# A change to a kernel

A Trainium2 kernel in raw Bass. Each change is traced through the code before it is run; then its result is given, and at the end why.

## The inputs

From the reference program:

~~~python
kernel_name = 'mk_adj_ffn_d2_adj_r2_13e86f'
~~~

The reference program's inputs, by name, type and shape:

~~~text
x: float32 [128, 128, 128]
adj: int32 [128, 128]
L0_gnn_W: float32 [128, 128]
L0_gnn_a: float32 [256, 1]
L0_ffn_gamma: float32 [128]
L0_ffn_beta: float32 [128]
L0_ffn_Wr: float32 [128, 8]
L0_ffn_br: float32 [8]
L0_ffn_W1: float32 [8, 128, 256]
L0_ffn_b1: float32 [8, 256]
L0_ffn_W2: float32 [8, 256, 128]
L0_ffn_b2: float32 [8, 128]
L1_gnn_W: float32 [128, 128]
L1_gnn_a: float32 [256, 1]
L1_ffn_router_w: float32 [32, 128]
L1_ffn_router_b: float32 [32]
L1_ffn_W1: float32 [32, 128, 32]
L1_ffn_b1: float32 [32, 32]
L1_ffn_W2: float32 [32, 32, 128]
L1_ffn_b2: float32 [32, 128]
~~~

## The kernel

This version passes the check below. Parts that the changes do not touch are left out, as marked.

~~~python
from contextlib import ExitStack
import concourse.bass as bass
from concourse import mybir
F32 = mybir.dt.float32
BF16 = mybir.dt.bfloat16
I32 = mybir.dt.int32
U32 = mybir.dt.uint32
ALU = mybir.AluOpType
ACT = mybir.ActivationFunctionType
AX = mybir.AxisListType
P = 128
NGRAPH = 128
G = 4
T = G * P
NG = NGRAPH // G
NTOK = NGRAPH * P
E0, H0 = 8, 256
E1, H1 = 32, 32
EPS = 1e-5
SLOPE = (0.2, 0.01)
MASKED = -(2.0 ** 100)
REGION = NTOK + 2 * P
NB = (E0 * (E0 - 1) // 2, E1)
NTILE = (NTOK // P + NB[0] - 1, NTOK // P)
SINGLE = NTILE[1] // 4
QUADS = SINGLE + E1 // 2 // 4
SECOND = {i: i - 2 for i in range(3, QUADS + 2)}
SECOND[1] = 0
DUMMY = (NB[0] // 2 * REGION, NTOK + NB[1] // 2 * REGION)
FILLS = (NB[0], NB[1] // 2)
KD = 2 * H1 + 2
ROW = 132
WLO, WHI, RS, ID = 128, 129, 130, 131
RA = ROW
NOWHERE = 1 << 20
EW = H0 + 2
PW = 2 * EW
VW = H1 + 1 + P
XW = P + 1
TWOS = [(t, 2) for t in range(0, NTILE[0] - 1, 2)] + [(t, 1) for t in range(NTILE[0] // 2 * 2, NTILE[0])]
OF_TILE = [(j, t - a) for j, (a, k) in enumerate(TWOS) for t in range(a, a + k)]
NX, NS, ND = 7, 10, 4
APART = 6
def first_of_two(n):
    return 0 if n % NS < (n - APART) % NS else 1
BATCH = [[(2 * b, 2) for b in range(NG // 2)] for l in range(2)]
ORDER = [(l * NG + g, k) for l in range(2) for g, k in BATCH[l]]
OF_GROUP = {g + d: b for b, (g, k) in enumerate(ORDER) for d in range(k)}
LAST = {g + k - 1: b for b, (g, k) in enumerate(ORDER)}
EARLY = 8
SNAP = 6
def parts(b):
    g, k = ORDER[b]
    i = g % NG + k - 1 + 6
    if k < 4:
        return i, i, i, i + 1
    return (i, i + 1, i + 2, i + 3) if i < NG - 1 else (i, i + 1, i + 1, i + 2)
PART = [[{parts(b)[p]: b for b in range(len(ORDER)) if ORDER[b][0] // NG == l} for p in range(4)] for l in range(2)]
RB = 4 * G
LOGITS = (T - G * E0, T - G * E1)
def program(nc, x, adj, W_0, a_0, gamma, beta, Wr, br, W1_0, b1_0, W2_0, b2_0,
            W_1, a_1, rw, rb, W1_1, b1_1, W2_1, b2_1, out):
    with ExitStack() as ctx:
        def sb(name, shape, dt=F32):
            return ctx.enter_context(nc.sbuf_tensor(name, shape, dt))
        sems = {}
        def sem(name):
            if name not in sems:
                sems[name] = ctx.enter_context(nc.semaphore(name))
            return sems[name]
        def after(eng, name, n, per=1, k=None):
            if n >= 0:
                eng.wait_ge(sem(name), per * n + (per if k is None else k))
        bank = [ctx.enter_context(nc.psum_tensor(f"bank{i}", [P, T], F32)) for i in range(8)]
        TP, XP, HB, SM = bank[0], bank[1], bank[4], bank[7]
        SB, AB = bank[2:4], bank[5:7]
        xs0 = nc.dram_tensor("xs0", [DUMMY[0] + P, ROW], F32, kind="Internal").ap()
        xs1 = nc.dram_tensor("xs1", [DUMMY[1] + P, ROW], F32, kind="Internal").ap()
        xs = (xs0, xs1)
        x2d = nc.dram_tensor("x2d", [NTOK, XW], F32, kind="Internal").ap()
        wpd = nc.dram_tensor("wpd", [NB[0] * P, PW], F32, kind="Internal").ap()
# ... lines 82 to 133 left out
        shift = sb("shift", [P, E1 // 2, 2])
        pad = sb("pad", [P, ROW])
        xb = [sb(f"xb{s}", [P, G, XW]) for s in range(NX)]
        xs_ = sb("xs_", [P, G, P])
# ... lines 138 to 194 left out
        fillf = sb("fillf", [P, E1])
        filli = [sb(f"filli{l}", [P, FILLS[l]], I32) for l in range(2)]
        tabf = [sb("tabf0", [P, 4, 2]), sb("tabf1", [P, 2, 1])]
        tab = [sb("tab0", [8, P], I32), sb("tab1", [2, P], I32)]
        look = sb("look", [P, 4, NB[0]])
        found = sb("found", [P, 4, EARLY, NB[0]])
        snapi = sb("snapi", [P, NB[0]], I32)
        fulls = sb("fulls", [P, NB[0]], I32)
# ... lines 203 to 206 left out
        skip = sb("skip", [P, NB[0]])
        ge8 = sb("ge8", [P, EARLY, NB[0]])
        gc8 = sb("gc8", [P, EARLY, NB[0]])
        bk8 = sb("bk8", [P, EARLY])
        st8 = sb("st8", [P, EARLY])
        off8 = sb("off8", [P, EARLY])
        tabf8 = sb("tabf8", [P, 4, EARLY])
        tab8 = sb("tab8", [P, 4, EARLY], I32)
        nt = sb("nt", [P, E1 // 2, 2])
        at = sb("at", [P, E1 // 2, 2])
# ... lines 217 to 224 left out
        with ExitStack() as early:
            def raw(name, shape, dt=F32):
                return early.enter_context(nc.sbuf_tensor(name, shape, dt))
            adj_i = raw("adj_i", [P, P], I32)
            adj_f = raw("adj_f", [P, P])
            arow = raw("arow", [P, 2, 2, P])
            wprod = raw("wprod", [P, 2, 2, P])
            w1raw = raw("w1raw", [P, E0 * H0])
            w1g = raw("w1g", [P, E0 * H0])
            b2raw = raw("b2raw", [P, E0 * P])
            v1raw = raw("v1raw", [P, E1 * H1])
        NXI, NW, NO = 20, 6, 14
        with ExitStack() as first_mixture:
            def fm(name, shape):
                return first_mixture.enter_context(nc.sbuf_tensor(name, shape, F32))
            xi = [fm(f"xi{s}", [P, ROW]) for s in range(NXI)]
            wt = [fm(f"wt{s}", [P, PW]) for s in range(NW)]
            xn = [fm(f"xn{s}", [P, P]) for s in range(2)]
            xnT = [fm(f"xnT{s}", [P, P]) for s in range(2)]
            hT = [fm(f"hT{s}", [P, 4, P]) for s in range(2)]
            xr = [fm(f"xr{s}", [P, P]) for s in range(3)]
            ya = [fm(f"ya{s}", [P, P]) for s in range(2)]
            ob = fm("ob", [P, NO, XW])
            st2 = [fm(f"st2_{s}", [P, 6]) for s in range(2)]
            mv2 = [fm(f"mv2_{s}", [P, 2, 2]) for s in range(2)]
            ve2 = fm("ve2", [P, 2])
        TX = [bank[0][:, 0:P], bank[1][:, 0:P]]
        HID = [bank[2][:, :].rearrange("p (j s) -> p j s", j=4), bank[3][:, :].rearrange("p (j s) -> p j s", j=4)]
        YB = [bank[4][:, 0:2 * P], bank[5][:, 0:2 * P]]
        NXQ, NOQ, NVQ = 12, 8, 5
        xq = [sb(f"xq{s}", [P, G, ROW]) for s in range(NXQ)]
        xnq = sb("xnq", [P, G, P])
        xnqT = sb("xnqT", [P, T])
        vq = [sb(f"vq{s}", [P, G, H1 + 1]) for s in range(NVQ)]
        oq = [sb(f"oq{s}", [P, G, P]) for s in range(NOQ)]
        TQ, HQ, YQ = bank[0], bank[1:3], bank[3:5]
        def numbers(engine, ap, top):
            return nc.values_load_multi_w_load_instructions(
                ap, engines=[engine], min_val=0, max_val=top,
                skip_runtime_bounds_check_because="the table is made from counts of rows")[1]
        def column(engine, l, k, t, top):
            n = min(8, NTILE[l] - t)
            if l == 0 and t < EARLY:
                return numbers(engine, tab8[0:1, k, t:t + n], top)
            t = t - EARLY if l == 0 else t
            k = 2 * k + t // P if l == 0 else k
            return numbers(engine, tab[l][k:k + 1, t % P:t % P + n], top)
        def rows_out(t):
            j = OF_TILE[t][0]
            return sem(f"x2_out{j % 8}"), 16 * sum(TWOS[a][1] for a in range(j % 8, j + 1, 8))
        vflat = vt[:, :, :].rearrange("p e c -> p (e c)")
        def g4(t):
            return t[:, :].rearrange("p (g f) -> p g f", g=G)
        block = ctx.enter_context(nc.Block())
        @block.sync
        def _(sp):
            def const(name, dst_, src):
                sp.dma_start(dst_, src).then_inc(sem(name), 16)
            def load(n):
                l, g = divmod(n, NG)
                after(sp, "x1", n - NX)
                sp.dma_start(xb[n % NX][:, :, 0:(P, XW)[l]], xg[l][g]).then_inc(sem(f"x_in{n % NX}"), 16)
            def fills(l, half):
                sp.wait_ge(sem("fill_row"), l + 1)
                for r in numbers(mybir.EngineType.SP, filli[l][0:1, 0:(16, 8)[l]], DUMMY[l] - P):
                    sp.dma_start(xs[l][bass.ds(r, P), :], pad[:, :]).then_inc(sem(f"filled{l}"), 16)
            def scattered(l):
                for s in range(NS):
                    uses = sum(1 for n in range((l + 1) * NG) if n % NS == s)
                    sp.wait_ge(sem(f"scattered{s}"), 16 * G * uses)
                sp.wait_ge(sem(f"filled{l}"), 16 * (FILLS[l] + 1))
            load(0)
            const("graph_in", wraw[0][:, 0:P], W_0)
            const("graph_in", wraw[1][:, 0:P], W_1)
            for l, a in enumerate((a_0, a_1)):
                const("graph_in", arow[:, l, :, :], a.rearrange("(o k f) u -> o k (f u)", o=1, k=2).broadcast_to([P, 2, P]))
            const("adj_in", adj_i[:, :], adj)
            load(1)
            const("route_in", gcol[:, :], gamma.rearrange("(p u) -> p u", u=1))
            const("route_in", bcol[:, :], beta.rearrange("(p u) -> p u", u=1))
            const("route_in", wr_sb[:, :], Wr)
            const("route_in", brrow[:, :], br.rearrange("(u e) -> u e", u=1).broadcast_to([P, E0]))
            const("route_in", rw_row[:, :], rw)
            const("route_in", cl[1][:, :], rb.rearrange("(u e) -> u e", u=1).broadcast_to([P, E1]))
            const("w1_in", w1raw[:, :].rearrange("p (e h) -> p e h", e=E0), W1_0.rearrange("e d h -> d e h"))
            const("w1_in", b1row[:, :], b1_0.rearrange("e (c p) -> (e c) p", c=2))
            for n in range(2, NX):
                load(n)
            for c in range(2):
                const("w2_in", w2s[:, c * E0 * P:(c + 1) * E0 * P].rearrange("p (e d) -> p e d", e=E0),
                      W2_0[:, c * P:(c + 1) * P, :].rearrange("e p d -> p e d"))
            const("b2_in", b2raw[:, :], b2_0.rearrange("(u e) d -> u (e d)", u=1).broadcast_to([P, E0 * P]))
            const("v_in", v1raw[:, :].rearrange("p (e h) -> p e h", e=E1), W1_1.rearrange("e d h -> d e h"))
            sp.wait_ge(sem("vt_zero"), 1)
            const("v2_in", vt[0:H1, :, H1 + 1:VW], W2_1.rearrange("e h d -> h e d"))
            const("v2_in", vt[H1:H1 + 1, :, H1 + 1:VW], b2_1.rearrange("(u e) d -> u e d", u=1))
            sp.dma_start(vt[0:H1, :, H1], b1_1.rearrange("e h -> h e"), allow_slow_non_contiguous=True).then_inc(sem("v2_in"), 16)
            sp.dma_start(b1d[:, :], b1_1.rearrange("(r k) h -> (k h) r", k=2), allow_slow_non_contiguous=True).then_inc(sem("meet_in"), 16)
            const("meet_in", w2d[0:2 * H1, :, :], W2_1.rearrange("(r k) h d -> (k h) r d", k=2))
            const("meet_in", w2d[2 * H1:KD, :, :], b2_1.rearrange("(r k) d -> k r d", k=2))
            sp.wait_ge(sem("pad"), 2)
            for l in range(2):
                sp.dma_start(xs[l][DUMMY[l]:DUMMY[l] + P, :], pad[:, :]).then_inc(sem(f"filled{l}"), 16)
            pairs = [(a, b) for a in range(E0) for b in range(a + 1, E0)]
            for n in range(NX, NG):
                load(n)
                if n == NX + 1:
                    sp.wait_ge(sem("w1c"), 1)
                    sp.wait_ge(sem("spare"), 4)
                for k in range(max(2 * (n - NX - 1), 0), min(2 * (n - NX - 1) + 2, len(pairs))):
                    for h in range(2):
                        sp.dma_start(wpd[k * P:(k + 1) * P, h * EW:(h + 1) * EW],
                                     w1c[:, pairs[k][h], :]).then_inc(sem("wpd"), 16)
            def rows_in(t):
                sp.dma_start(xi[t % NXI][:, :], xs0[bass.ds(row[t % 8], P), :]).then_inc(sem(f"tile_in{t % NXI}"), 16)
            def weights_in(t):
                after(sp, "gelu", t - NW)
                sp.dma_start(wt[t % NW][:, :], wpd[bass.ds(wrow[t % 8], P), :]).then_inc(sem(f"wt_in{t % NW}"), 16)
            sp.wait_ge(sem("wpd"), 16 * 2 * len(pairs))
            sp.wait_ge(sem("table"), 1)
            for s in range(NS):
                sp.wait_ge(sem(f"scattered{s}"), 16 * G * sum(1 for n in range(2 * SNAP + 2) if n % NS == s))
            row = column(mybir.EngineType.SP, 0, 0, 0, DUMMY[0])
            wrow = column(mybir.EngineType.SP, 0, 1, 0, (NB[0] - 1) * P)
            for t in range(NW):
                rows_in(t)
                weights_in(t)
            for t in range(NW, EARLY):
                rows_in(t)
            fills(0, 0)
            for t in range(NW, EARLY):
                weights_in(t)
            scattered(0)
            sp.wait_ge(sem("table"), 2)
            for t in range(EARLY, NTILE[0]):
                if t >= NXI:
                    sp.wait_ge(*rows_out(t - NXI))
                if t % 8 == 0:
                    row = column(mybir.EngineType.SP, 0, 0, t, DUMMY[0])
                    wrow = column(mybir.EngineType.SP, 0, 1, t, (NB[0] - 1) * P)
                rows_in(t)
                weights_in(t)
            for t in range(NTILE[0] - 15, NTILE[0], 2):
                sp.wait_ge(*rows_out(t))
            for n in range(NG, 2 * NG):
                load(n)
            fills(1, 0)
            scattered(1)
            sp.wait_ge(sem("table"), 3)
            for t in range(4 * QUADS):
                j, q = divmod(t, 4)
                if q == 0 and j >= NXQ:
                    sp.wait_ge(sem(f"stored{(j - NXQ) % NOQ}"), 16 * G * ((j - NXQ) // NOQ + 1))
                if t % 8 == 0:
                    if j < SINGLE:
                        row = column(mybir.EngineType.SP, 1, 0, t, DUMMY[1])
                    else:
                        row = numbers(mybir.EngineType.SP, meeti[0:1, t - NTILE[1]:t - NTILE[1] + 8], DUMMY[1])
                sp.dma_start(xq[j % NXQ][:, q, :], xs1[bass.ds(row[t % 8], P), :]).then_inc(sem(f"tile_in{j % NXQ}"), 16)
            for s in range(NOQ):
                uses = sum(1 for j in range(QUADS) if j % NOQ == s)
                sp.wait_ge(sem(f"stored{s}"), 16 * G * uses)
        @block.gpsimd
        def _(pool):
            pool.memset(ident[:, :], 0.0).then_inc(sem("zeroed"), 1)
            pool.wait_ge(sem("zeroed"), 1)
            pool.affine_select(out=ident[:, :], in_=ident[:, :], compare_op=ALU.not_equal, fill=1.0, base=0,
                               pattern=[[-1, P]], channel_multiplier=1).then_inc(sem("ident"), 1)
            pool.memset(neghalf[:, :], -0.5)
            for h in range(2):
                pool.memset(eps[:, h, h * G:(h + 1) * G], EPS)
                pool.memset(eps[:, h, (1 - h) * G:(2 - h) * G], EPS * EPS / (1.0 + EPS))
            pool.memset(eps1[:, :], EPS).then_inc(sem("eps"), 1)
            def spreads(l, i):
                n = l * NG + i
                enters, leaves = l == 0 and i + 1 < NG, i >= 5
                h = first_of_two(n + 1)
                after(pool, "moments", n + 1)
                if enters:
                    after(pool, "xn_g", n + 1 - NS)
                if leaves:
                    m = n - 5
                    s = m % NS
                    if m >= NS:
                        pool.wait_ge(sem(f"scattered{s}"), 16 * G * (m // NS))
                after(pool, "rstd", n)
                own = slice(0, 2 * G) if enters and leaves else slice(h * G, (h + 1) * G) if enters else slice((1 - h) * G, (2 - h) * G)
                e = eps[:, h, own] if l == 0 else eps1[:, :]
                v = var[:, own] if l == 0 else mv[:, :, 1]
                pool.tensor_tensor(ve[:, own], v, e, ALU.add).then_inc(sem("var_eps"), 1)
                after(pool, "var_eps", n + 1)
                if enters and leaves:
                    low, high = sorted([(n + 1) % NS, s])
                    column_ = [RA, RS] if low != s else [RS, RA]
                    (whole, half, row) = staged[:, low:high + 1:high - low, :, RS].ap
                    lower = staged[:, low, :, column_[0]]
                    to = bass.AP(tensor=lower.tensor, offset=lower.offset,
                                 ap=[list(whole), [half[0] + column_[1] - column_[0], 2], list(row)])
                    pool.tensor_tensor(to, ve[:, :].rearrange("p (h g) -> p h g", h=2),
                                       neghalf[:, :].rearrange("p (h g) -> p h g", h=2), ALU.pow).then_inc(sem("rstd"), 1)
                else:
                    to = stag[(n + 1) % NS][:, :, RA] if enters else stag[s][:, :, RS]
                    pool.tensor_tensor(to, ve[:, own], neghalf[:, own], ALU.pow).then_inc(sem("rstd"), 1)
                if leaves:
                    pool.iota(stag[s][:, :, ID].bitcast(I32), pattern=[[P, G]], base=T * (i - 5),
                              channel_multiplier=1).then_inc(sem("ids"), 1)
            pool.wait_ge(sem("eps"), 1)
            spreads(0, -1)
            for e in range(E0):
                pool.memset(powers[:, e:e + 1], 2.0 ** (E0 - 1 - e))
            for k, (a, b) in enumerate((a, b) for a in range(E0) for b in range(a + 1, E0)):
                pool.memset(codes[:, k:k + 1], 2.0 ** (E0 - 1 - a) + 2.0 ** (E0 - 1 - b))
            pool.iota(revi[:, :], pattern=[[-1, E1]], base=E1, channel_multiplier=0)
# ... lines 438 to 442 left out
            pool.memset(onesb[:, :], 1.0).then_inc(sem("onesb"), 1)
            pool.memset(pad[:, :], 0.0).then_inc(sem("pad"), 1)
            pool.wait_ge(sem("onesb"), 1)
            pool.affine_select(out=below[:, :], in_=onesb[:, :], compare_op=ALU.is_gt, fill=0.0, base=0,
                               pattern=[[1, P]], channel_multiplier=-1)
            pool.wait_ge(sem("pad"), 1)
            pool.memset(pad[:, ID:ID + 1].bitcast(I32), NOWHERE).then_inc(sem("pad"), 1)
            pool.memset(vt[:, :, :], 0.0).then_inc(sem("vt_zero"), 1)
            def scatter(n, half):
                l, g = divmod(n, NG)
                s, b = n % NS, OF_GROUP[n]
                after(pool, "dst", b)
                after(pool, "ids", n)
                for q in (2 * half, 2 * half + 1):
                    c = (n - ORDER[b][0]) * G + q
                    pool.indirect_dma_start(out=xs[l], out_offset=bass.IndirectOffsetOnAxis(ap=dst[b % ND][:, c:c + 1], axis=0),
                                            in_=stag[s][:, q, 0:ROW], in_offset=None).then_inc(sem(f"scattered{s}"), 16)
            def graph_layer(l):
                leave = {}
                step = 0
                for g, k in BATCH[l]:
                    for d in range(k):
                        step = max(step + 1, parts(OF_GROUP[l * NG + g])[3])
                        leave[step] = g + d
                for i in range(max(leave) + 1):
                    if (0, 5)[l] <= i < NG + 5 - 2 * l:
                        spreads(l, i)
                    if l == 1 and NG + 2 <= i < NG + 4:
                        spreads(l, i + 1)
                    if l == 0 and i == 4:
                        pool.memset(side[:, :], 1.0)
                        for s in range(2):
                            pool.memset(hrT[s][0:KD, :], 1.0)
                        pool.iota(placei[:, :], pattern=[[1, P]], base=0, channel_multiplier=0).then_inc(sem("sides"), 1)
                        for k, (cut, sign, value) in enumerate(((H1, -1, -1.0), (2 * H1, -1, 1.0))):
                            pool.wait_ge(sem("sides"), 1 + k)
                            pool.affine_select(out=side[:, :], in_=side[:, :], compare_op=ALU.is_gt, fill=value, base=cut,
                                               pattern=[[0, 1]], channel_multiplier=sign).then_inc(sem("sides"), 1)
                        pool.wait_ge(sem("sides"), 3)
                        pool.affine_select(out=side[:, :], in_=side[:, :], compare_op=ALU.not_equal, fill=-1.0, base=-(2 * H1 + 1),
                                           pattern=[[0, 1]], channel_multiplier=1)
                        pool.tensor_scalar(placef[:, :], placei[:, :], 0.5, None, ALU.add).then_inc(sem("sides"), 1)
                        pool.wait_ge(sem("sides"), 4)
                        pool.tensor_tensor(place[:, :], placef[:, :], side[:, 0:1].broadcast_to([P, P]), ALU.mult).then_inc(sem("sides"), 1)
                    if l == 0 and i == 5:
                        for k, pair in enumerate((a, b) for a in range(E0) for b in range(a + 1, E0)):
                            for h in range(2):
                                last = pool.memset(look[:, 2 + h, k:k + 1], float(P * pair[h]))
                        last.then_inc(sem("sides"), 1)
                    if l == 0 and i == 3:
                        pool.wait_ge(sem("b2_in"), 16)
                        pool.tensor_scalar(b2s[:, :], b2raw[:, :], -1.0, None, ALU.add).then_inc(sem("b2_less"), 1)
                    if i in leave:
                        scatter(l * NG + leave[i], 0)
                        scatter(l * NG + leave[i], 1)
            graph_layer(0)
            def rows_leave(j, half):
                a, k = TWOS[j]
                after(pool, "x2_rstd", j)
                for t in range(a + half, min(a + half + 1, a + k)):
                    pool.indirect_dma_start(out=x2d, out_offset=bass.IndirectOffsetOnAxis(ap=xi[t % NXI][:, ID:ID + 1].bitcast(U32), axis=0),
                                            in_=ob[:, t % NO, :], in_offset=None, bounds_check=NTOK - 1,
                                            oob_is_err=False).then_inc(sem(f"x2_out{j % 8}"), 16)
# ... lines 506 to 519 left out
            for j in range(QUADS):
                after(pool, "oq", j)
                for q in range(4):
                    pool.indirect_dma_start(out=orow, out_offset=bass.IndirectOffsetOnAxis(
                        ap=xq[j % NXQ][:, q, ID:ID + 1].bitcast(U32), axis=0),
                        in_=oq[j % NOQ][:, q, :], in_offset=None, bounds_check=NTOK - 1,
                        oob_is_err=False).then_inc(sem(f"stored{j % NOQ}"), 16)
        @block.vector
        def _(dve):
            links = [0]
            def link(op):
                op.then_inc(sem("link"), 1)
                links[0] += 1
                dve.wait_ge(sem("link"), links[0])
            def settled():
                dve.wait_ge(sem("link"), links[0])
            def mark(op):
                op.then_inc(sem("link"), 1)
                links[0] += 1
                return op
            def stats(half, src):
                for q in range(G):
                    last = dve.bn_stats(st[:, half * G + q, :], src[:, q, 0:P])
                mark(last)
            def stats1(m):
                for q in range(G):
                    last = dve.bn_stats(st[:, q, :], stag[m % NS][:, q, 0:P])
                link(last)
                after(dve, "var_eps", m + APART - 1)
                for q in range(G):
                    last = dve.bn_aggr(mv[:, q, :], st[:, q, :])
                last.then_inc(sem("moments"), 1)
            def spread_parts(i):
# ... lines 553 to 555 left out
                def one():
                    settled()
                    mark(dve.tensor_tensor(dm[:, own], st[:, own, 1], st[:, own, 4], ALU.subtract))
                    mark(dve.tensor_tensor(sm[:, own], st[:, own, 2], st[:, own, 5], ALU.add))
                def two():
                    settled()
                    mark(dve.scalar_tensor_tensor(qm[:, own], dm[:, own], 0.25, dm[:, own], ALU.mult, ALU.mult))
                def three():
                    settled()
                    after(dve, "var_eps", i)
                    dve.scalar_tensor_tensor(var[:, own], sm[:, own], 1.0 / P, qm[:, own], ALU.mult, ALU.add).then_inc(sem("moments"), 1)
                return one, two, three
            dve.wait_ge(sem("x_in0"), 16)
            stats(first_of_two(0), xb[0])
# ... lines 570 to 603 left out
            def tables(part):
                if part == 1:
                    return numbers_ready()
                for s in range(2):
                    dve.memset(hqT[s][H1:H1 + 1, :], 1.0)
# ... lines 609 to 651 left out
            def residual(n):
                l = n // NG
                after(dve, "er", n)
                if n >= NS:
                    dve.wait_ge(sem(f"scattered{n % NS}"), 16 * G * (n // NS))
                to = stag[n % NS][:, :, 0:P]
                if l == 0:
                    link(dve.scalar_tensor_tensor(qq[:, :, :], ee[:, :, :], 1.0, xb[n % NX][:, :, 0:P], ALU.min, ALU.add))
                    dve.tensor_tensor(to, qq[:, :, :], rl[:, :, :], ALU.add).then_inc(sem("x1"), 1)
                else:
                    dve.tensor_tensor(to, xb[n % NX][:, :, 0:P], rl[:, :, :], ALU.add).then_inc(sem("x1"), 1)
            def scores(n):
                l = n // NG
                after(dve, "s_ps", n)
                after(dve, "exps", n - 1)
                link(dve.reduce_max(nmax[:, :], g4(SB[n % 2]), AX.X, negate=True))
                dve.scalar_tensor_tensor(nm[:, :], nmax[:, :], SLOPE[l], nmax[:, :], ALU.mult, ALU.min).then_inc(sem("nm"), 1)
            def ge3(t, k, E):
                return t[:, 0:k * G * E].rearrange("p (g e) -> p g e", e=E)
            def logits(n):
                E = (E0, E1)[n // NG]
                g, k = ORDER[OF_GROUP[n]]
                after(dve, "lg_ps", n)
                after(dve, "rstd", n + APART)
                o = (n - g) * G
                dve.tensor_tensor(ge3(lgb, k, E)[:, o:o + G, :], SM[:, LOGITS[n // NG]:LOGITS[n // NG] + G * E].rearrange("p (g e) -> p g e", g=G),
                                  stag[n % NS][:, :, RS:RS + 1].broadcast_to([P, G, E]), ALU.mult).then_inc(sem("lg"), 1)
            def wide(c, k, E):
                return c[:, 0:k * G].unsqueeze(2).broadcast_to([P, k * G, E])
            def rows(t, k, E):
                return t[:, 0:E].unsqueeze(1).broadcast_to([P, k * G, E])
            def best(src, k, E, r, m, key):
                a, c = ge3(la, k, E), ge3(lk, k, E)
                link(dve.reduce_max(m[:, 0:k * G], src, AX.X))
                link(dve.tensor_tensor(a, src, wide(m, k, E), ALU.is_ge))
                link(dve.tensor_tensor(c, a, rows(r, k, E), ALU.mult))
                link(dve.reduce_max(key[:, 0:k * G], c, AX.X))
            def first0(b, k):
                E = E0
                L = ge3(lg, k, E)
                link(dve.tensor_tensor(L, ge3(lgb, k, E), rows(cl[0], k, E), ALU.add))
                best(L, k, E, powers, ma, k1)
            def second0(b, k):
                E = E0
                L = ge3(lg, k, E)
                link(dve.tensor_tensor(ge3(la, k, E), rows(powers, k, E), wide(k1, k, E), ALU.is_equal))
                link(dve.scalar_tensor_tensor(L, ge3(la, k, E), -1e38, L, ALU.mult, ALU.add))
                best(L, k, E, powers, mb, k2)
            def pair0(b, k):
                w = k * G
                mark(dve.tensor_tensor(ka[:, 0:w], k1[:, 0:w], k2[:, 0:w], ALU.add))
                dve.tensor_tensor(sd[:, 0:w], k1[:, 0:w], k2[:, 0:w], ALU.is_gt)
                after(dve, "th", b - 1)
                mark(dve.tensor_tensor(hd[:, 0:w], ma[:, 0:w], mb[:, 0:w], ALU.subtract))
                settled()
                dve.scalar_tensor_tensor(hd[:, 0:w], sd[:, 0:w], 0.5, hd[:, 0:w], ALU.subtract, ALU.mult).then_inc(sem("hd"), 1)
                after(dve, "rank_ps", b - 1)
                dve.tensor_tensor(ge3(oh, k, NB[0]), rows(codes, k, NB[0]), wide(ka, k, NB[0]), ALU.is_equal).then_inc(sem("oh"), 1)
            def route1(b, k):
                E = E1
                link(dve.tensor_tensor(ge3(lg, k, E), ge3(lgb, k, E), rows(cl[1], k, E), ALU.add))
                best(ge3(lg, k, E), k, E, rev, ma, k1)
                after(dve, "rank_ps", b - 1)
                dve.tensor_tensor(ge3(oh, k, E), rows(rev, k, E), wide(k1, k, E), ALU.is_equal).then_inc(sem("oh"), 1)
            def places(b):
                g, k = ORDER[b]
                l, w = g // NG, k * G
                B = NB[l]
# ... lines 720 to 737 left out
                if b >= ND:
                    for m in range(ORDER[b - ND][0], sum(ORDER[b - ND])):
                        dve.wait_ge(sem(f"scattered{m % NS}"), 16 * G * (m // NS + 1))
                with nc.allow_low_precision(reason="row numbers are whole and below 2**24"):
                    dve.reduce_sum(dst[b % ND][:, 0:w], ge3(posoh, k, B), AX.X,
                                   apply_absolute_value=True).then_inc(sem("dst"), 1)
                after(dve, "base", b)
            def expert_table():
                B, R = E1, E1 // 2
# ... lines 747 to 749 left out
                n2 = cnt[:, :].rearrange("p (r k) -> p r k", k=2)
                dve.tensor_scalar(filli[1][:, :], pairs[:, :, 0], 0.0, None, ALU.add).then_inc(sem("fill_row"), 1)
                link(dve.tensor_tensor(cnt[:, :], end[:, :], flat(first[1]), ALU.subtract))
                link(dve.tensor_scalar(cnti[:, 0:R], n2[:, :, 1], 0.0, None, ALU.add))
# ... lines 754 to 781 left out
                link(dve.tensor_tensor(ge[:, 0, :], ohb[:, 0, :], flat(at), ALU.mult))
                dve.tensor_scalar(tb[:, 0:1], w, float(B), float(DUMMY[1]), ALU.is_equal, ALU.mult)
                link(dve.reduce_sum(rbs[:, 0:1], ge[:, 0, :], AX.X))
                dve.tensor_scalar(tabf[1][:, 1, :], w, B - 1.0, float(VW), ALU.min, ALU.mult)
# ... lines 786 to 789 left out
            def early_table(part):
                B, N = NB[0], EARLY
# ... lines 792 to 837 left out
            def tile_table(l):
                if l == 1:
                    return expert_table()
                B = NB[l]
                end = base[len(BATCH[0]) % 2 if l == 0 else len(ORDER) % 2][:, 0:B]
# ... lines 843 to 845 left out
                link(dve.tensor_tensor(fillf[:, 0:B], end, s, ALU.mult))
                dve.tensor_tensor(filli[l][:, 0:B], fillf[:, 0:B], sh, ALU.add).then_inc(sem("fill_row"), 1)
                link(dve.tensor_tensor(cnt[:, 0:B], end, f, ALU.subtract))
                link(dve.tensor_scalar(cnti[:, 0:B], cnt[:, 0:B], P - 1.0, None, ALU.add))
# ... lines 850 to 866 left out
                link(dve.tensor_tensor(ta[:, :], off[:, :], tabf[0][:, 1, :], ALU.mult))
                dve.tensor_scalar(tb[:, :], bk[:, :], float(B), float(DUMMY[0]), ALU.is_equal, ALU.mult)
                link(dve.scalar_tensor_tensor(tc[:, :], ta[:, :], float(P), tabf[0][:, 0, :], ALU.mult, ALU.add))
                dve.tensor_scalar(tabf[0][:, 1, :], bk[:, :], B - 1.0, float(P), ALU.min, ALU.mult)
# ... lines 871 to 873 left out
            def graph_layer(l):
                at = 0 if l == 0 else len(BATCH[0])
                for i in range(NG + 8):
# ... lines 877 to 917 left out
                    if l == 0:
                        for p, part in enumerate((first0, second0, pair0)):
                            if i in PART[0][p]:
                                b = PART[0][p][i]
# ... lines 922 to 936 left out
            def scaled(t):
                dve.wait_ge(sem(f"tile_in{t % NXI}"), 16 * (t // NXI + 1))
                after(dve, "xn_ps", t - 2)
                dve.tensor_scalar(xn[t % 2][:, :], xi[t % NXI][:, 0:P], xi[t % NXI][:, RS:RS + 1], None,
                                  ALU.mult).then_inc(sem("xn"), 1)
            experts = [[], []]
            def biased(t, h):
                if t == EARLY:
                    dve.wait_ge(sem("table"), 2)
                if t % 8 == 0:
                    experts[h] = column(mybir.EngineType.DVE, 0, 2 + h, t, (E0 - 1) * P)
                if h == 1:
                    after(dve, "biased", 2 * t)
                to, x = xr[t % 3][:, :], xi[t % NXI]
                dve.scalar_tensor_tensor(to, b2s[:, bass.ds(experts[h][t % 8], P)], x[:, (WLO, WHI)[h]:(WLO, WHI)[h] + 1],
                                         x[:, 0:P] if h == 0 else to, ALU.mult, ALU.add).then_inc(sem("biased"), 1)
            scaled(0)
# ... lines 954 to 1019 left out
        def _(act):
            act.wait_ge(sem("ident"), 1)
            act.activation(identb[:, :], ident[:, :], ACT.Copy).then_inc(sem("identb"), 1)
            def spare(k):
                after(act, "spare_ps", k)
                if k < 4:
                    act.activation(w1c[:, 2 * k:2 * k + 2, 0:H0], TP[:, :].rearrange("p (e h) -> p e h", e=2),
                                   ACT.Copy).then_inc(sem("spare"), 1)
                else:
                    act.wait_ge(sem("v2_in"), 16 * 3)
                    act.activation(vt[:, (k - 4) * 16:(k - 3) * 16, 0:H1], TP[:, :].rearrange("p (e h) -> p e h", e=16),
                                   ACT.Copy).then_inc(sem("spare"), 1)
            def graph_layer(l):
                for i in range(NG + 8):
                    n = l * NG + i
                    if 0 <= i - 1 < NG:
                        after(act, "tx_ps", n - 1)
                        after(act, "s_ps", n - 2)
                        act.activation(xT[:, :], TP[:, :], ACT.Copy).then_inc(sem("xT"), 1)
                    if l == 0 and i - 1 in PART[0][2]:
                        b = PART[0][2][i - 1]
                        after(act, "hd", b)
                        act.activation(th[:, 0:ORDER[b][1] * G], hd[:, 0:ORDER[b][1] * G], ACT.Tanh).then_inc(sem("th"), 1)
                    if 0 <= i - 2 < NG:
                        m = n - 2
                        after(act, "nm", m)
                        after(act, "pm", m - 1)
                        S = g4(SB[m % 2])
                        for q in range(G):
                            act.activation(p1[:, q, :], S[:, q, :], ACT.Exp, bias=nm[:, q:q + 1])
                            last = act.activation(p2[:, q, :], S[:, q, :], ACT.Exp, bias=nm[:, q:q + 1], scale=SLOPE[l])
                        last.then_inc(sem("exps"), 1)
                    if l == 0 and 2 <= i < 8:
                        spare(i - 2)
                    if 0 <= i - 4 < NG:
                        m = n - 4
                        after(act, "att_ps", m)
                        after(act, "rinv", m)
                        after(act, "x1", m - 1)
                        for q in range(G):
                            z = AB[m % 2][:, q * P:(q + 1) * P]
                            if l == 0:
                                act.activation(ee[:, q, :], z, ACT.Exp, scale=rinv[m % 3][:, q:q + 1])
                            last = act.activation(rl[:, q, :], z, ACT.Relu, scale=rinv[m % 3][:, q:q + 1])
                        last.then_inc(sem("er"), 1)
                    if 0 <= i - 5 < NG:
                        after(act, "x1_ps", n - 5)
                        after(act, "lg_ps", n - 6)
                        act.activation(x1T[:, :], XP[:, :], ACT.Copy).then_inc(sem("x1T"), 1)
                    if i < NG:
                        act.wait_ge(sem(f"x_in{n % NX}"), 16 * (n // NX + 1))
                        if l == 0:
                            after(act, "rstd", n)
                        after(act, "tx_ps", n - 1)
                        for q in range(G):
                            inverse = stag[n % NS][:, q, RA:RA + 1] if l == 0 else xb[n % NX][:, q, P:XW]
                            last = act.activation(xs_[:, q, :], xb[n % NX][:, q, 0:P], ACT.Copy, scale=inverse)
                        last.then_inc(sem("xn_g"), 1)
                    if 0 <= i - 1 < NG:
                        m = n - 1
                        after(act, "h_ps", m)
                        after(act, "att_ps", m - 3)
                        act.activation(hg[m % 3][:, :], HB[:, :], ACT.Copy).then_inc(sem("hg"), 1)
                    if 0 <= i - 2 < NG:
                        after(act, "pt_ps", n - 2)
                        after(act, "att_ps", n - 3)
                        act.activation(pt[:, :], XP[:, :], ACT.Copy).then_inc(sem("pt"), 1)
            def fills(l):
                act.wait_ge(sem("fill_row"), l + 1)
                for r in numbers(mybir.EngineType.Activation, filli[l][0:1, (16, 8)[l]:FILLS[l]], DUMMY[l] - P):
                    act.dma_start(xs[l][bass.ds(r, P), :], pad[:, :]).then_inc(sem(f"filled{l}"), 16)
            graph_layer(0)
            act.activation(warm[:, 0:1], neghalf[:, 0:1], ACT.Gelu)
            fills(0)
            for t in range(NTILE[0]):
                after(act, "l1", t)
                after(act, "l2", t - 2)
                for j in range(4):
                    c = (j // 2) * EW + H0 + j % 2
                    last = act.activation(hT[t % 2][:, j, :], HID[t % 2][:, j, :], ACT.Gelu, bias=wt[t % NW][:, c:c + 1])
                last.then_inc(sem("gelu"), 1)
            act.activation(warm[:, 0:1], neghalf[:, 0:1], ACT.Exp)
            graph_layer(1)
            for k in range(2):
                last = act.activation(w1d[:, :, k * H1:(k + 1) * H1], vt[:, :, 0:H1].rearrange("p (r k) h -> p r k h", k=2)[:, :, k, :], ACT.Copy)
            last.then_inc(sem("w1d"), 1)
            fills(1)
            act.wait_ge(sem("table"), 3)
            act.wait_ge(sem("v2_in"), 16 * 3)
            act.wait_ge(sem("meet_in"), 16 * 3)
            def copies(j):
                if j % 2 == 0:
                    expert[:] = column(mybir.EngineType.Activation, 1, 1, 4 * j, (E1 - 1) * VW)
                after(act, "hq_ps", j - NVQ)
                after(act, "hqT", j - NVQ)
                for q in range(4):
                    last = act.activation(vq[j % NVQ][:, q, :], vflat[:, bass.ds(expert[4 * (j % 2) + q], H1 + 1)], ACT.Copy)
                last.then_inc(sem("vq"), 1)
            def inner(j):
                after(act, "hq_ps", j)
                if j < SINGLE:
                    after(act, "yq", j - 2)
                elif j >= SINGLE + 2:
                    after(act, "hdT", j - 2 - SINGLE)
                else:
                    act.wait_ge(sem("sides"), 1)
                for q in range(4):
                    c = slice(q * P, (q + 1) * P)
                    if j < SINGLE:
                        last = act.activation(hqT[j % 2][0:H1, c], HQ[j % 2][0:H1, c], ACT.Relu, bias=vq[j % NVQ][0:H1, q, H1:H1 + 1])
                    else:
                        r = 4 * (j - SINGLE) + q
                        last = act.activation(hrT[j % 2][0:2 * H1, c], HQ[j % 2][0:2 * H1, c], ACT.Relu, bias=b1d[:, r:r + 1])
                last.then_inc(sem("hqT"), 1)
            expert = []
            copies(0)
            copies(1)
            for i in range(QUADS + 1):
                if 2 <= i + 1 < SINGLE:
                    copies(i + 1)
                if i < QUADS:
                    after(act, "xq_ps", i)
                    after(act, "hq_ps", i - 1)
                    act.activation(xnqT[:, :], TQ[:, :], ACT.Copy).then_inc(sem("xnqT"), 1)
                if i == 0:
                    inner(0)
                elif i > 1:
                    inner(i - 1)
        @block.tensor
        def _(pe):
            pe.wait_ge(sem("wraw"), 1)
            for l in range(2):
                last = pe.matmul(SM[:, l * (P + 2):(l + 1) * (P + 2)], cmat[:, :], wraw[l][:, :], start=(l == 0), stop=(l == 1),
                                 skip_group_check=True)
            last.then_inc(sem("wcat_ps"), 1)
            pe.wait_ge(sem("identb"), 1)
            def routing_weights(part):
                if part == 0:
                    pe.wait_ge(sem("route_in"), 16 * 6)
                    pe.transpose(SM[:, 0:E1], rw_row[:, :], ident[0:E1, 0:E1]).then_inc(sem("rwT_ps"), 1)
                    return
                pe.wait_ge(sem("gk"), 1)
                pe.wait_ge(sem("rwT"), 1)
                pe.matmul(SM[:, 0:E0], cmat[:, :], wrg[:, :], start=True, stop=False, skip_group_check=True)
                pe.matmul(SM[:, E0:E0 + E1], cmat[:, :], rwT[:, :], start=False, stop=False, skip_group_check=True)
                pe.matmul(SM[:, E0 + E1:E0 + E1 + E0], bcol[:, 0:1].broadcast_to([P, P]), wr_sb[:, :], start=False, stop=True,
                          skip_group_check=True).then_inc(sem("wrc_ps"), 1)
            def first_bias(part):
                if part == 0:
                    pe.wait_ge(sem("w1_in"), 16 * 2)
                    pe.wait_ge(sem("bdiag"), 1)
                    for k in range(E0 * 2):
                        last = pe.matmul(AB[1][0:E0 * 2, 0:P], bdiag[:, k, :], w1raw[:, k * P:(k + 1) * P], start=(k == 0),
                                         stop=(k == E0 * 2 - 1))
                    last.then_inc(sem("b1_ps"), 1)
                else:
                    pe.wait_ge(sem("b1t"), 1)
                    pe.transpose(AB[1][:, P:P + E0 * 2], b1t[:, :], ident[0:E0 * 2, 0:E0 * 2]).then_inc(sem("b1_ps"), 1)
            def spare(k):
                if k < 4:
                    pe.wait_ge(sem("w1g"), 1)
                    pe.matmul(TP[:, :], cmat[:, :], w1g[:, k * T:(k + 1) * T], start=True, stop=True).then_inc(sem("spare_ps"), 1)
                else:
                    pe.wait_ge(sem("v_in"), 16)
                    pe.matmul(TP[:, :], cmat[:, :], v1raw[:, (k - 4) * T:(k - 3) * T], start=True,
                              stop=True).then_inc(sem("spare_ps"), 1)
            def turn(to, src, done):
                for q in range(G):
                    last = pe.transpose(to[:, q * P:(q + 1) * P], src[:, q, 0:P], ident[:, :])
                last.then_inc(sem(done), 1)
            def graph_layer(l):
                E = (E0, E1)[l]
                B = NB[l]
                def rows_turned(m):
                    if l * NG <= m < (l + 1) * NG:
                        after(pe, "x1", m)
                        after(pe, "pt", min(m + 2, l * NG + NG - 1))
                        after(pe, "x1T", m - 1)
                        turn(XP, stag[m % NS], "x1_ps")
                for i in range(NG + 8):
                    n = l * NG + i
                    if 0 <= i - 1 < NG:
# ... lines 1202 to 1215 left out
                        S = SB[m % 2]
# ... lines 1217 to 1281 left out
            for i in range(NTILE[0] + 3):
# ... lines 1283 to 1287 left out
                if 0 <= i - 1 < NTILE[0]:
                    t = i - 1
                    pe.wait_ge(sem(f"wt_in{t % NW}"), 16 * (t // NW + 1))
                    after(pe, "xnT", t)
                    after(pe, "gelu", t - 2)
                    for j in range(4):
                        c = (j // 2) * EW + (j % 2) * P
                        last = pe.matmul(HID[t % 2][:, j, :], wt[t % NW][:, c:c + P], xnT[t % 2][:, :], start=(j == 0),
                                         stop=(j == 3), skip_group_check=True)
                    last.then_inc(sem("l1"), 1)
                if i >= 3:
                    t = i - 3
                    if t == EARLY:
                        pe.wait_ge(sem("table"), 2)
                    u = t - EARLY
                    expert = [numbers(mybir.EngineType.PE, tab8[0:1, 2 + h, t:t + 1] if u < 0 else
                                      tab[0][2 * h + 4 + u // P:2 * h + 5 + u // P, u % P:u % P + 1], (E0 - 1) * P)[0]
                              for h in range(2)]
                    after(pe, "gelu", t)
                    after(pe, "l2_read", t - 2)
                    for h in range(2):
                        e = expert[h]
                        to = YB[t % 2][:, h * P:(h + 1) * P]
                        for c in range(2):
                            last = pe.matmul(to, hT[t % 2][:, 2 * h + c, :], w2s[:, bass.ds(e + c * E0 * P, P)],
                                             start=(h == 0 and c == 0), stop=(h == 1 and c == 1), skip_group_check=True)
                    last.then_inc(sem("l2"), 1)
# ... lines 1315 to 1318 left out
            for i in range(QUADS + 2):
# ... lines 1320 to 1325 left out
                if j >= 0:
                    if j % 2 == 0 and j < SINGLE:
                        expert = column(mybir.EngineType.PE, 1, 1, 4 * j, (E1 - 1) * VW)
                    if j < SINGLE:
                        after(pe, "hqT", j)
# ... lines 1331 to 1333 left out
                    for q in range(4):
                        c = slice(q * P, (q + 1) * P)
                        if j < SINGLE:
                            h = hqT[j % 2][0:H1 + 1, c]
                            w = vflat[0:H1 + 1, bass.ds(expert[4 * (j % 2) + q] + (H1 + 1), P)]
                        else:
                            h = hdT[j % 2][:, c]
# ... lines 1341 to 1360 left out
_INS = ["x", "adj", "L0_gnn_W", "L0_gnn_a", "L0_ffn_gamma", "L0_ffn_beta", "L0_ffn_Wr", "L0_ffn_br", "L0_ffn_W1",
        "L0_ffn_b1", "L0_ffn_W2", "L0_ffn_b2", "L1_gnn_W", "L1_gnn_a", "L1_ffn_router_w", "L1_ffn_router_b",
        "L1_ffn_W1", "L1_ffn_b1", "L1_ffn_W2", "L1_ffn_b2"]
def kernel(**inputs):
# ... lines 1365 to 1369 left out
    for name in _INS:
        a = np.ascontiguousarray(inputs[name])
        arrays[f"in_{name}"] = a
        args.append(nc.dram_tensor(f"in_{name}", a.shape, mybir.dt.from_np(a.dtype), kind="ExternalInput").ap())
    o = nc.dram_tensor("out", [NGRAPH, P, P], F32, kind="ExternalOutput").ap()
    program(nc, *args, o)
    r = run_bass_kernel_spmd(nc, [arrays], core_ids=[0])
    return r.results[0]["out"]
~~~

## The check

Each version is built for the chip and then run in the instruction-level simulator with its race detector on. The run must end, and the outputs must be finite and agree with the reference within bounds. A version can fail by a data race, a semaphore race, a deadlock, NaN or inf, wrong values, a read of memory that it has not written, or a refusal by the build. The simulator fills memory that was never written with NaN and refuses most reads of bytes that still belong to an earlier tile.

## Change 1, to the kernel above

~~~diff
--- before.py
+++ after.py
@@ -284,10 +284,11 @@
                 l, g = divmod(n, NG)
                 after(sp, "x1", n - NX)
                 sp.dma_start(xb[n % NX][:, :, 0:(P, XW)[l]], xg[l][g]).then_inc(sem(f"x_in{n % NX}"), 16)
-            def fills(l, half):
+            def fill(l, r):
+                sp.dma_start(xs[l][bass.ds(r, P), :], pad[:, :]).then_inc(sem(f"filled{l}"), 16)
+            def fill_numbers(l):
                 sp.wait_ge(sem("fill_row"), l + 1)
-                for r in numbers(mybir.EngineType.SP, filli[l][0:1, 0:(16, 8)[l]], DUMMY[l] - P):
-                    sp.dma_start(xs[l][bass.ds(r, P), :], pad[:, :]).then_inc(sem(f"filled{l}"), 16)
+                return numbers(mybir.EngineType.SP, filli[l][0:1, 0:(16, 8)[l]], DUMMY[l] - P)
             def scattered(l):
                 for s in range(NS):
                     uses = sum(1 for n in range((l + 1) * NG) if n % NS == s)
@@ -351,9 +352,10 @@
                 weights_in(t)
             for t in range(NW, EARLY):
                 rows_in(t)
-            fills(0, 0)
-            for t in range(NW, EARLY):
-                weights_in(t)
+            for k, r in enumerate(fill_numbers(0)):
+                fill(0, r)
+                if k in (8, 10):
+                    weights_in(NW + (k - 8) // 2)
             scattered(0)
             sp.wait_ge(sem("table"), 2)
             for t in range(EARLY, NTILE[0]):
@@ -368,7 +370,8 @@
                 sp.wait_ge(*rows_out(t))
             for n in range(NG, 2 * NG):
                 load(n)
-            fills(1, 0)
+            for r in fill_numbers(1):
+                fill(1, r)
             scattered(1)
             sp.wait_ge(sem("table"), 3)
             for t in range(4 * QUADS):
@@ -1084,13 +1087,16 @@
                         after(act, "pt_ps", n - 2)
                         after(act, "att_ps", n - 3)
                         act.activation(pt[:, :], XP[:, :], ACT.Copy).then_inc(sem("pt"), 1)
-            def fills(l):
+            def fill(l, r):
+                act.dma_start(xs[l][bass.ds(r, P), :], pad[:, :]).then_inc(sem(f"filled{l}"), 16)
+            def fill_numbers(l):
                 act.wait_ge(sem("fill_row"), l + 1)
-                for r in numbers(mybir.EngineType.Activation, filli[l][0:1, (16, 8)[l]:FILLS[l]], DUMMY[l] - P):
-                    act.dma_start(xs[l][bass.ds(r, P), :], pad[:, :]).then_inc(sem(f"filled{l}"), 16)
+                return numbers(mybir.EngineType.Activation, filli[l][0:1, (16, 8)[l]:FILLS[l]], DUMMY[l] - P)
             graph_layer(0)
             act.activation(warm[:, 0:1], neghalf[:, 0:1], ACT.Gelu)
-            fills(0)
+            empties = fill_numbers(0)
+            for r in empties[0:4]:
+                fill(0, r)
             for t in range(NTILE[0]):
                 after(act, "l1", t)
                 after(act, "l2", t - 2)
@@ -1098,12 +1104,15 @@
                     c = (j // 2) * EW + H0 + j % 2
                     last = act.activation(hT[t % 2][:, j, :], HID[t % 2][:, j, :], ACT.Gelu, bias=wt[t % NW][:, c:c + 1])
                 last.then_inc(sem("gelu"), 1)
+                if t < EARLY:
+                    fill(0, empties[4 + t])
             act.activation(warm[:, 0:1], neghalf[:, 0:1], ACT.Exp)
             graph_layer(1)
             for k in range(2):
                 last = act.activation(w1d[:, :, k * H1:(k + 1) * H1], vt[:, :, 0:H1].rearrange("p (r k) h -> p r k h", k=2)[:, :, k, :], ACT.Copy)
             last.then_inc(sem("w1d"), 1)
-            fills(1)
+            for r in fill_numbers(1):
+                fill(1, r)
             act.wait_ge(sem("table"), 3)
             act.wait_ge(sem("v2_in"), 16 * 3)
             act.wait_ge(sem("meet_in"), 16 * 3)
~~~

### Trace

1. The diff, hunk by hunk.
 - SP: `fills(l, half)` becomes `fill(l, r)` (one DMA from `pad` into `xs[l]`, semaphore `filled{l}`) and `fill_numbers(l)` (wait on `fill_row`, registers from `filli[l]`).
 - SP, layer 0: the 16 fills are interleaved with `weights_in(6)` and `weights_in(7)` (buffers `wt0`, `wt1`, semaphore `gelu`).
 - SP, layer 1: the same 8 fills in a plain loop.
 - ACT: `fills(l)` is split the same way.
 - ACT, layer 0: four fills before the expert loop.
 - ACT expert loop: after `gelu` of `t < EARLY`, one fill `empties[4 + t]`.
 - ACT, layer 1: plain loop as before.

2. The helpers. SP's slice for layer 0 is `filli[0][0:1, 0:16]`, and ACT's is `filli[0][0:1, 16:28]`, since `FILLS[0] = 28`. `filli` is written by DVE with `then_inc(sem("fill_row"), 1)`, and `fill_numbers` keeps `wait_ge(sem("fill_row"), l + 1)` before the load. Destination, source and increment of each DMA are unchanged. Layer 1 issues 8 from each queue, the same as before, in the same places. Nothing is lost there.

3. Do the counts still meet `sp.wait_ge(sem(f"filled{l}"), 16 * (FILLS[l] + 1))`? For layer 0 the target is 16·29 = 464. SP gives 16 fills plus the one into the `DUMMY` rows, so 17. ACT gives `empties[0:4]`, then indices 4 to 11 for t = 0 to 7, so 12. The sum is 29, with no index missed or repeated.

4. SP interleaving. `weights_in(t)` begins `after(sp, "gelu", t - NW)`. At k = 8 it is `weights_in(6)`, waiting for `gelu` ≥ 1; at k = 10 it is `weights_in(7)`, waiting for `gelu` ≥ 2. Could these block SP for good? ACT's `gelu` 0 needs `l1` 0, which needs `wt_in0` and tile 0, both issued earlier in `for t in range(NW)`. ACT's own four fills before the loop need only `fill_row`. `gelu` 1 is similar. SP therefore passes k = 8 and k = 10, then issues fills up to 15. `wrow` is still the first column's registers, and `wrow` was already live across the fills. The register set on SP is 8 + 8 + 16 in both versions.

5. Buffer `wt[0]` is overwritten by `weights_in(6)` after `gelu` 0; that increment follows both ACT's reading of the bias columns and PE's `l1` 0, which ACT awaited. The reuse is ordered.

6. Do the late ACT fills touch rows that something else is reading? Tiles from t = 8 on are read after `scattered(0)`, which waits for all 29. The early tiles 0 to 7 were already issued by SP in the earlier version with no wait between them and ACT's fills on the other queue, and that version passed, so for the check's inputs the addresses they take must already be disjoint from ACT's fills; the table code that sets them is left out. `pad` is only read. No new overlap shows.

7. ACT's late fills now depend on its expert loop. Does anything that loop needs depend on those fills? The last one, `empties[11]`, is issued after `gelu` of t = 7. SP's order is: rows 0..7, fills with weights 6 and 7, then `scattered(0)`, then `sem("table")` ≥ 2, then `for t in range(EARLY, NTILE[0])` with `rows_in(8)` first. So `tile_in8` cannot be incremented until `filled0` reaches 464, hence not until ACT has passed `gelu` 7.

8. What does `gelu` 7 need? `after(act, "l1", 7)` and `after(act, "l2", 5)`. PE runs `for i in range(NTILE[0] + 3)`; `l1` of t sits at i = t + 1, under `if 0 <= i - 1 < NTILE[0]`, and `l2` of t at i = t + 3. So both `l1` 7 and `l2` 5 are issued in PE's trip i = 8.

9. What stands before them in that trip? Lines 1283 to 1287 are left out. They come ahead of the `l1` block. The printed parts fix much of them: DVE's `scaled(t)` writes `xn[t % 2]` and waits on `xn_ps` of t - 2, `TX` has two banks, and `l1` waits on `xnT` of t = i - 1. The transposing of `xn` into `TX` must be on PE, and the `l1` block is offset by one trip; the stage at offset zero is therefore the transpose of tile i, guarded by `xn`. If so, trip i = 8 first waits for `xn` ≥ 9.

10. Run the boundary. `xn` of tile 8 comes from `scaled(8)`, which begins `dve.wait_ge(sem("tile_in8"), 16)`. That DMA is `rows_in(8)`, behind `scattered(0)`. Trip t = 6 on ACT: `l1` 6 is in PE trip i = 7, whose transpose needs only tile 7, already loaded; `gelu` 6 completes and `empties[10]` goes out. `filled0` then stands at 16·(17 + 11) = 448. SP needs 464. ACT waits for `l1` 7; PE waits in trip 8 for `xn` of tile 8; DVE waits for `tile_in8`; SP waits for `empties[11]`, which sits behind ACT's wait. The cycle closes by one tile.

11. Could a middle case escape? PE executes its stream in program order here: the Trainium skill says matmuls start and complete in order and only weight loads are pulled ahead, so `l1` 7 cannot pass a transpose that is blocked on a semaphore in the same trip. Only a different arrangement of the left-out five lines, with the transpose of tile i - 1 in trip i, would escape; that would leave the one-trip offset without purpose. In the earlier version `filled0` depended on no `gelu`, so the same order of PE work was harmless.

12. DVE's loop after `scaled(0)` is left out as well; if it scales tile 8 before copying `xnT` of 7 the same stop arises there.

13. Weighing. Counts, addresses, registers and `wt` reuse close. The fault met first is the cycle of step 10, which does not depend on timing: fill 11 on ACT follows `gelu` 7, while tile 8 cannot load before that fill. The one soft point is the left-out transpose stage. The forecast is a deadlock in the first mixture, with `filled0` at 448 of 464.

Verdict before the run: it deadlocks (chance of passing: 17 in 100).

### Result

The version deadlocked.

~~~text
DeadlockException: Deadlock detected!
simulate(): machine quiescent with 5 timeline(s) still parked — deadlock:
  Core 0: ACT waits for PE, PE waits for DVE, DVE waits for SP, SP waits for ACT.
  Core 0: ACT is stuck at I-17475 (EventSemaphore, just before kernel.py:1105): l1 (Sem231) is 7 and must be >= 8. PE I-22751 (Matmult, kernel.py:1304) would add 1, but comes 6 instructions after I-22743, where PE is stuck; 147 more instructions would add to it.
  Core 0: PE is stuck at I-22743 (EventSemaphore, just before kernel.py:1296): xn (Sem228) is 8 and must be >= 9. DVE I-9463 (TensorScalarPtr, kernel.py:943) would add 1, but comes 1 instruction after I-9462, where DVE is stuck; 146 more instructions would add to it.
  Core 0: DVE is stuck at I-9462 (EventSemaphore, just before kernel.py:943): tile_in8 (Sem151) is 0 and must be >= 16. SP I-486 (DMACopy, kernel.py:340) would add 16, but comes 4 instructions after I-447, where SP is stuck; 19 more instructions would add to it.
  Core 0: SP is stuck at I-447 (EventSemaphore, just before kernel.py:262): filled0 (Sem118) is 448 and must be >= 464. ACT I-17484 (DMACopy, kernel.py:1091) would add 16, but comes 6 instructions after I-17475, where ACT is stuck.
  Core 0: PL is stuck at I-4947 (EventSemaphore, just before kernel.py:514): ob (Sem192) is 2 and must be >= 4. DVE I-9487 (BNStatsAggregate, kernel.py:994) would add 1, but comes 13 instructions after I-9462, where DVE is stuck; 152 more instructions would add to it.
~~~

## Trying a fix

Step 10 found this fault: ACT before line 1105 has `l1` at 7 of 8, PE `xn` at 8 of 9, DVE `tile_in8` at 0 of 16, SP `filled0` at 448 of 464. The missing 16 are `empties[11]`, issued after `gelu` 7; it must leave by `gelu` 6.

~~~diff
--- before.py
+++ after.py
@@ -1096,5 +1096,5 @@
             act.activation(warm[:, 0:1], neghalf[:, 0:1], ACT.Gelu)
             empties = fill_numbers(0)
-            for r in empties[0:4]:
+            for r in empties[0:5]:
                 fill(0, r)
             for t in range(NTILE[0]):
@@ -1105,6 +1105,6 @@
                     last = act.activation(hT[t % 2][:, j, :], HID[t % 2][:, j, :], ACT.Gelu, bias=wt[t % NW][:, c:c + 1])
                 last.then_inc(sem("gelu"), 1)
-                if t < EARLY:
-                    fill(0, empties[4 + t])
+                if t < EARLY - 1:
+                    fill(0, empties[5 + t])
             act.activation(warm[:, 0:1], neghalf[:, 0:1], ACT.Exp)
             graph_layer(1)
~~~

Five fills before the loop and seven after `gelu` 0 to 6 cover indices 0 to 11 once, so `filled0` reaches 464. The failed run had `l1` at 7 and 448 already counted, so it got past `gelu` 6 without tile 8. The waits of `weights_in(6)` and `weights_in(7)` were met too. The remaining risk is a later fault that the stop hid, such as a race around the spread fills; their rows and the final wait are unchanged, so it weighs little. Chance of passing: 93 in 100.

The patched version passed the check.

The pass confirms that the ring is gone and that all 29 increments of `filled0`, 16 each, arrive. It cures the fault and keeps seven of ACT's layer-0 fills inside the expert loop; the price is that one more fill, five in place of four, is issued ahead of the loop. The SP interleaving passed only together with it. Layer 1's plain loops need no mending. The patched version was not run on a chip.

## Why change 1 failed

A queue on which another queue waits must issue its last counted DMA before any wait of its own that needs what the other queue loads only after that count is complete. The rule comes from the code's semaphore waits in each engine's instruction order, so a chip would hang too (not run). The earlier kernel was protected because ACT issued all its layer-0 fills before any wait on `l1`.

The trace in hindsight. The forecast was right, by the true cause. Steps 7 to 10 decided it, and they hold. Steps 9 and 10 rested on left-out lines for PE's wait on `xn`; the message settles that doubt, since that wait stands ahead of the matmul that adds to `l1`. Step 12's alternative stays open: DVE does stand at `tile_in8`, but the message does not say whether it had copied `xnT` of 7 by then. Step 6's disjointness of early tiles and fills rests on unseen table code; the patched version's pass agrees with it for the check's inputs and proves no more.

To carry over. When DMAs are moved into a consumer loop on one queue, and another queue waits for all of them before loading more, check the trip of the last one: everything ahead of it must complete with only the tiles loaded before that wait, although a pipelined engine may ask for the next tile first.
